# A change to a kernel

A Trainium2 kernel in raw Bass. Each change is traced through the code before it is run; then its result is given, and at the end why.

## The inputs

The reference program's inputs, by name, type and shape:

~~~text
x: float32 [2048, 128]
adj: float32 [2048, 2048]
L0_gnn_W: float32 [128, 128]
L0_gnn_bias: float32 [128]
L0_gnn_b: float32 [1]
L0_ffn_gate_w: float32 [128, 16]
L0_ffn_gate_b: float32 [16]
L0_ffn_w1: float32 [16, 128, 256]
L0_ffn_w2: float32 [16, 128, 256]
L0_ffn_w3: float32 [16, 256, 128]
L1_gnn_W1: float32 [64, 128]
L1_gnn_W2: float32 [64, 64]
L1_gnn_W3: float32 [64, 128]
L1_gnn_U1: float32 [2, 128, 128]
L1_gnn_U2: float32 [2, 128, 128]
L1_gnn_ln_g: float32 [128]
L1_gnn_ln_b: float32 [128]
L1_ffn_Wr: float32 [128, 8]
L1_ffn_br: float32 [8]
L1_ffn_W1: float32 [8, 128, 256]
L1_ffn_b1: float32 [8, 256]
L1_ffn_W2: float32 [8, 256, 128]
L1_ffn_b2: float32 [8, 128]
L1_ffn_gamma: float32 [128]
L1_ffn_beta: float32 [128]
~~~

## The kernel

This version passes the check below. Parts that the changes do not touch are left out, as marked.

~~~python
import math
from contextlib import ExitStack
import concourse.bass as bass
from concourse import mybir
ALU = mybir.AluOpType
ACT = mybir.ActivationFunctionType
F32 = mybir.dt.float32
BF16 = mybir.dt.bfloat16
I32 = mybir.dt.int32
U32 = mybir.dt.uint32
AX_X = mybir.AxisListType.X
P = 128
N = 2048
D = 128
NT = N // P
CH = 512
NC = N // CH
TPC = CH // P
# ... lines 19 to 21 left out
        self.eng, self.sem, self.base, self.n = eng, sem, 0, 0
# ... lines 23 to 32 left out
        self.base = i * per + self.outer
# ... lines 34 to 36 left out
        self.base, self.n = 0, self.outer + times * self.per
def bcast(ap, shape):
    return ap.to_broadcast(shape)
def build(nc, x, adj, L0_gnn_W, L0_gnn_bias, L0_gnn_b, L0_ffn_gate_w, L0_ffn_gate_b, L0_ffn_w1,
# ... lines 41 to 43 left out
    with ExitStack() as ctx:
        def sb(name, shape, dt=F32):
            return ctx.enter_context(nc.sbuf_tensor(name, shape, dt))
        def sem(name):
            return ctx.enter_context(nc.semaphore(name))
        adjT = sb("adjT", [P, NT, N], BF16)
        big = sb("big", [P, 16384])
        res = sb("res", [P, NT, D])
        xn = sb("xn", [P, NT, D])
        xnT = sb("xnT", [P, N])
# ... lines 54 to 59 left out
        ident = sb("ident", [P, P])
        identb = sb("identb", [P, P], BF16)
        ones = sb("ones", [P, P])
        hacc = sb("hacc", [P, NT, D])
# ... lines 64 to 67 left out
        bank = ctx.enter_context(nc.psum_tensor("bank", [P, 8, CH], F32))
# ... lines 69 to 87 left out
        def inv_std(ch, ts=slice(0, NT)):
            inv_root(ch, rstd[:, ts], var[:, ts], newt[:, ts])
        def mean_var(ch, ts=slice(0, NT), eps=LN_EPS):
# ... lines 91 to 98 left out
        def transpose_in(pe, src, ready, value, done, banks=(4, 5, 6, 7)):
# ... lines 100 to 154 left out
        parts = sb("parts", [P, 3, NT, D], BF16)
# ... lines 156 to 215 left out
        with nc.Block() as block:
# ... lines 217 to 252 left out
            def _(pool):
# ... lines 254 to 263 left out
                for m in (ident, identb):
                    nc.gpsimd.affine_select(out=m[:, :], in_=m[:, :], compare_op=ALU.not_equal, fill=1.0, base=0,
                                            pattern=[[-1, P]], channel_multiplier=1).then_inc(identities, 1)
# ... lines 267 to 276 left out
                nc.gpsimd.affine_select(out=upper, in_=ones[:, :], compare_op=ALU.is_gt, fill=0.0, base=0,
                                        pattern=[[1, P]], channel_multiplier=-1).then_inc(b_upper, 1)
# ... lines 279 to 636 left out
            def _(pe):
# ... lines 638 to 656 left out
                def score(q):
# ... lines 658 to 662 left out
                    for k in range(2):
                        jt = 2 * p + k
# ... lines 665 to 667 left out
                def gather(q):
# ... lines 669 to 676 left out
                    for k in range(2):
                        jt = 2 * p + k
# ... lines 679 to 816 left out
        STEPS = L1_gnn_U1.shape[0]
        TOP_P = 0.9
        G = 2
        NG = NT // G
        GW = G * P
        NSEG = (8, 16)
        ROUNDS = (4, 5)
# ... lines 824 to 831 left out
        (prob, mk, MT) = carve(2 * G * N, G * N, NT * GW)
        prob = prob.rearrange("p (b s n) -> p b s n", b=2, s=G)
        mk = mk.rearrange("p (s n) -> p s n", s=G)
        raw = prob[:, 1, 0, 0:P]
        raw1 = prob[:, 1, 0, P:2 * P]
# ... lines 837 to 847 stand in the diff
        UT = sb("UT", [P, 2 * STEPS, D])
# ... lines 849 to 853 left out
        top = sb("top", [P, G, 8 * max(ROUNDS)])
# ... lines 855 to 860 left out
        bt = sb("bt", [P, 13, G])
        (B_R1, B_S1, B_R2, B_S2, B_T2, B_TB, B_TB1, B_TG, B_Y, B_B, B_C, B_U, B_V) = range(13)
# ... lines 863 to 865 left out
        iota8 = sb("iota8", [P, 8])
# ... lines 867 to 872 stand in the diff
            return st[:, k, :]
        def S1(k, s):
            return st[:, k, s:s + 1]
        def names(prefix, *n):
            return [sem(prefix + "_" + x) for x in n]
        (c_ld, c_ldg, c_wt, c_wt_out, c_xn, c_xT, c_xT_v, c_xT_a, c_kk, c_kk_v, c_kk_a, c_qq, c_qq_v, c_qq_a, c_id,
# ... lines 879 to 893 stand in the diff
        w1all = kk[:, 0:ED * HD].rearrange("p (e h) -> p e h", e=ED)
        w2all = qq[:, 0:ED * HCD * D].rearrange("p (e k) -> p e k", e=ED)
        b2all = hacc[:, 0:ED, :]
# ... lines 897 to 899 left out
        r8 = hacc[:, ED + 5, 0:80].rearrange("p (k e) -> p k e", k=10)
        meanb = hacc[:, ED + 6, :]
# ... lines 902 to 906 left out
        y = mk[:, 0, :].rearrange("p (t d) -> p t d", t=NT)
        lnu = mk[:, 1, :].rearrange("p (t d) -> p t d", t=NT)
        (LG, MX, EX8, RW, LD, M8, SC) = range(7)
# ... lines 910 to 917 stand in the diff
        XB = (0, 1, 2, 3, 4)
        def chunk_of(ap, c):
            return ap[:, c * CH:(c + 1) * CH]
        def tile_of(ap, t):
            return ap[:, t * P:(t + 1) * P]
        with nc.Block() as block:
            @block.sync
            def _(sp):
# ... lines 926 to 946 left out
                sp.dma_start(wr, L1_ffn_Wr).then_inc(d_ld, 16)
                sp.dma_start(brb, bcast(L1_ffn_br.rearrange("(a n) -> a n", a=1), [P, ED])).then_inc(d_ld, 16)
                for c in range(NC):
                    sp.wait_ge(d_out, c + 1)
                    sp.dma_start(out.rearrange("(t p) d -> p t d", p=P)[:, c * TPC:(c + 1) * TPC, :],
                                 res[:, c * TPC:(c + 1) * TPC, :]).then_inc(d_store, 16)
                sp.wait_ge(d_store, 16 * NC)
# ... lines 954 to 966 stand in the diff
                    return bt[:, k, s:s + 1]
                def BI(k, s):
                    return bt[:, k, s:s + 1].bitcast(I32)
                def after_first(g, s):
                    b = g % 2
                    pool.wait_ge(tried, 4 * g + s + 1)
# ... lines 973 to 1011 left out
            def _(dve):
                ch = Chain(dve, cch_v)
                def since(v):
                    dve.wait_ge(cch_v, v)
                def op(ins):
                    ch.mark(ins)
                    return ch.n
# ... lines 1019 to 1030 left out
                def take_qq(n, c):
                    dve.wait_ge(c_qq, n * NC + c + 1)
                    nc.vector.tensor_copy(chunk_of(qq, c), bank[:, QB[n][c], :]).then_inc(c_qq_v, 1)
                take_xT(0, 0)
                take_xT(0, 2)
                for v in (ch.n,):
                    since(v)
                op(nc.vector.reciprocal(rinv[:, :], rinv[:, :]))
                take_kk(0, 1)
# ... lines 1040 to 1054 stand in the diff
                        dve.wait_ge(l_done, 4 * T + 4)
                        v = op(nc.vector.max(rm8[:, :], bank[:, 0:4, :].rearrange("p b n -> p (b n)")))
                    else:
                        for c in range(NC):
                            dve.wait_ge(l_done, 4 * T + c + 1)
# ... lines 1060 to 1067 left out
                def exact(b):
# ... lines 1069 to 1090 left out
                    for s in range(G):
# ... lines 1092 to 1100 left out
                        dve.drain()
                        nc.vector.scalar_tensor_tensor(out=ranks, in0=p_, scalar=v_, in1=p_, op0=ALU.is_gt,
                                                       op1=ALU.mult)
                        dve.drain()
                        nc.vector.tensor_tensor(m_, m_, ranks, ALU.add)
# ... lines 1106 to 1128 stand in the diff
                    b, gg = g % 2, n * NG + g
                    R8 = 8 * ROUNDS[n]
# ... lines 1131 to 1149 stand in the diff
                        op(nc.vector.tensor_scalar(S(FH), Z[:, b, :], -TOP_P, None, ALU.mult))
                    fh = ch.n
# ... lines 1152 to 1174 left out
                    since(v)
                    vV = op(nc.vector.tensor_reduce(S(V_), TV, AX_X, ALU.min))
                    if n == 0 and g + 1 < NG:
# ... lines 1178 to 1183 stand in the diff
                                out=tv[:, s, 0:R8], in0=top[:, s, 0:R8], scalar=S1(V_, s), in1=cum[:, s, 0:R8],
                                op0=ALU.is_equal, op1=ALU.mult, accum_out=S1(EX, s)))
# ... lines 1186 to 1196 left out
                        for s in range(G):
                            since(e[s])
                            op(nc.vector.match_replace(mk[:, s, :N // 2 - 1:-1], eq8[:, 1, s, :],
                                                       prob[:, b, s, :N // 2 - 1:-1], 0.0))
                            since(f[s])
# ... lines 1202 to 1207 stand in the diff
                    for s in range(G):
                        if n:
                            since(e[s])
# ... lines 1211 to 1214 left out
                    nc.vector.scalar_tensor_tensor(out=fl[:, 0:G], in0=Z[:, b, :], scalar=TOP_P * (1 - SLACK),
                                                   in1=S(SM), op0=ALU.mult, op1=ALU.is_gt).then_inc(flags_up, 1)
                    v = op(nc.vector.tensor_tensor(S(F_), S(SM), S(V_), ALU.subtract))
                    since(v)
                    nc.vector.scalar_tensor_tensor(out=fl[:, G:2 * G], in0=Z[:, b, :], scalar=TOP_P * (1 + SLACK),
# ... lines 1220 to 1227 stand in the diff
                    bad = dve.value_load(any4i[0:1, gg:gg + 1], min_val=0, max_val=P)
                    with dve.If(bad > 0):
                        if gg:
                            dve.wait_ge(pv_done, G * gg)
                        exact(b)
                    dve.sem_inc(m_ready, 1)
                    v = op(nc.vector.scalar_tensor_tensor(out=S(EM), in0=Z[:, b, :], scalar=1e-12, in1=S(SM),
                                                          op0=ALU.mult, op1=ALU.max))
# ... lines 1236 to 1245 stand in the diff
                dve.wait_ge(c_xT, n * NC + NC)
                nc.vector.tensor_copy(xnT[:, N - CH:N - GW], bank[:, LAST[0], 0:GW]).then_inc(c_xT_v, 1)
                dve.wait_ge(c_kk, n * NC + NC)
                nc.vector.tensor_copy(kk[:, N - CH:N - GW], bank[:, LAST[0], 0:GW]).then_inc(c_kk_v, 1)
# ... lines 1250 to 1252 left out
                def quad(v, p):
                    return v[:, p * TPC:(p + 1) * TPC, :]
                def psum_quad(b):
# ... lines 1256 to 1306 stand in the diff
                        stats_of(g - 2)
                stats_of(NG - 2)
                ch.sync()
                dve.wait_ge(c_ldg, 32)
                dve.wait_ge(c_resb, NT)
                dve.wait_ge(tq_done, 2 * NG * 4 * G)
                def two_norms(ts):
# ... lines 1314 to 1329 left out
                    for t in tiles:
# ... lines 1331 to 1337 stand in the diff
                dve.wait_ge(d_xT_out, NC + 1)
                ch.link(nc.vector.tensor_reduce(one[15], sums4, AX_X, ALU.add))
                nc.vector.tensor_scalar(meanb, ones[:, :], one[15], 1.0 / N, ALU.mult, ALU.mult).then_inc(d_meanb, 1)
                dve.wait_ge(d_ld, 96)
                dve.wait_ge(d_lg, 1)
                ch.link(nc.vector.tensor_tensor(r8[:, LG, :], bank[:, 0, 8:8 + ED], brb, ALU.add))
                ch.link(nc.vector.max(r8[:, MX, :], r8[:, LG, :]))
                nc.vector.tensor_scalar(one[0], r8[:, MX, 0:1], -1.0, None, ALU.mult).then_inc(d_nm, 1)
                dve.wait_ge(d_ex, 1)
                ch.link(nc.vector.reciprocal(one[2], one[1]))
                ch.link(nc.vector.tensor_scalar(r8[:, RW, :], r8[:, EX8, :], one[2], None, ALU.mult))
                ch.link(nc.vector.tensor_scalar(r8[:, LD, :], r8[:, RW, :], float(N), CAPACITY, ALU.mult, ALU.max))
                ch.link(nc.vector.reciprocal(r8[:, SC, :], r8[:, LD, :]))
# ... lines 1351 to 1358 stand in the diff
                v = op(nc.vector.max_index(idx8[:, :], r8[:, M8, :], r8[:, EX8, :]))
                nc.vector.tensor_tensor(one[6], r8[:, M8, 1:2], r8[:, M8, 0:1], ALU.subtract).then_inc(d_top, 1)
                since(v)
                dve.wait_ge(d_ldw, 32)
# ... lines 1363 to 1403 left out
            def _(act):
# ... lines 1405 to 1418 left out
                def take_kk(n, c):
                    act.wait_ge(c_kk, n * NC + c + 1)
                    nc.scalar.activation(chunk_of(kk, c), bank[:, KB[n][c], :], ACT.Copy).then_inc(c_kk_a, 1)
                def take_qq(n, c):
                    act.wait_ge(c_qq, n * NC + c + 1)
                    nc.scalar.activation(chunk_of(qq, c), bank[:, QB[n][c], :], ACT.Copy).then_inc(c_qq_a, 1)
                take_xT(0, 1)
                take_xT(0, 3)
                take_kk(0, 0)
# ... lines 1428 to 1435 stand in the diff
                    if gg >= 2:
                        act.wait_ge(f_ready, gg - 1)
                    if n == 0:
                        nc.scalar.activation(cand[:, b, s, :], cand[:, b, s, :], ACT.Exp, bias=negm[:, b, s:s + 1])
                    nc.scalar.activation(prob[:, b, s, :], bank[:, 0:4, :].rearrange("p b n -> p (b n)"), ACT.Exp,
                                         bias=negm[:, b, s:s + 1], accum_out=Z[:, b, s:s + 1]).then_inc(p_ready, 1)
                def below(g, s, k):
                    b, gg = g % 2, NG + g
# ... lines 1444 to 1456 left out
                def copy_MT(n, g, k):
                    gg = n * NG + g
                    s, q = divmod(k, 4)
                    act.wait_ge(tq_done, gg * 4 * G + k + 1)
                    if k == 0 and gg:
                        act.wait_ge(pv_done, G * gg)
# ... lines 1463 to 1492 stand in the diff
                        take_pv(g - 1)
# ... lines 1494 to 1500 left out
                nc.scalar.activation(xnT[:, N - GW:N], bank[:, LAST[1], 0:GW], ACT.Copy).then_inc(c_xT_a, 1)
                act.wait_ge(c_kk, NC + NC + 1)
                nc.scalar.activation(kk[:, N - GW:N], bank[:, LAST[1], 0:GW], ACT.Copy).then_inc(c_kk_a, 1)
# ... lines 1504 to 1514 stand in the diff
                    take_u(p)
                below(0, 1, 0)
                below(0, 0, 1)
                below(0, 1, 1)
# ... lines 1519 to 1533 stand in the diff
                                         accum_out=sums4[:, i:i + 1]).then_inc(d_xT_out, 1)
# ... lines 1535 to 1543 stand in the diff
                for c in range(NC):
                    for u in range(2 * HCD):
                        v = c * 2 * HCD + u
                        act.wait_ge(d_h, v + 1)
                        if u == 0 and c >= 2:
                            act.wait_ge(d_y, c - 1)
# ... lines 1550 to 1552 left out
            def _(pe):
# ... lines 1554 to 1575 left out
                def logits(n, g, s, ready=None):
                    T = (n * NG + g) * G + s
                    if T:
                        pe.wait_ge(p_ready, T)
                    for c in range(NC):
                        if ready:
                            ready(c)
                        lo = 64 * (c % 2)
# ... lines 1584 to 1610 stand in the diff
                        s, q = divmod(k, 4)
                        if k == 0:
                            pe.wait_ge(m_ready, gg + 1)
                        if gg or k >= 2:
                            pe.wait_ge(mt_out, gg * 4 * G + k - 1)
                        for j in range(4):
                            jt = 4 * q + j
                            mm = nc.tensor.transpose(bank[:, 5 + q % 2, j * P:(j + 1) * P],
                                                     mk[:, s, jt * P:(jt + 1) * P], ident[:, :])
                        mm.then_inc(tq_done, 1)
                def pv(n, g, s):
                    gg = n * NG + g
                    pe.wait_ge(mt_out, gg * 4 * G + 4 * (s + 1))
                    if s == 0:
# ... lines 1625 to 1631 stand in the diff
                    for jt in range(NT):
                        mm = nc.tensor.matmul(bank[:, 7, s * P:(s + 1) * P], MT[:, jt, s * P:(s + 1) * P],
                                              src[:, jt, :], start=(jt == 0), stop=(jt == NT - 1))
                    mm.then_inc(pv_done, 1)
# ... lines 1636 to 1641 stand in the diff
                    turn_x(0, c)
# ... lines 1643 to 1647 left out
                def ready0(c):
                    if c == 0:
                        pe.wait_ge(c_qq_v, 1)
# ... lines 1651 to 1659 stand in the diff
                    if g + 1 < NG:
# ... lines 1661 to 1663 left out
                    if g == NG - 1:
                        pe.wait_ge(p_ready, NG * G)
                        for c in range(3):
                            pe.wait_ge(xa_out, (c + 1) * TPC)
                            turn_x(1, c)
                    if g:
# ... lines 1670 to 1681 stand in the diff
                            make_kk(1, c)
                        pe.wait_ge(c_kk_a, 2 + 1)
                        make_qq(1, 0)
                pe.wait_ge(xa_out, NT)
# ... lines 1686 to 1697 left out
                def ready1(c):
                    if c == 0:
                        pe.wait_ge(c_qq_a, 2 + 1)
# ... lines 1701 to 1747 stand in the diff
                    for t in range(a, e):
                        pe.wait_ge(d_xn, t + 1)
                        mm = nc.tensor.transpose(bank[:, XB[i], (t - a) * P:(t - a + 1) * P], h[:, t, :], ident[:, :])
                    mm.then_inc(d_xT, 1)
                pe.wait_ge(d_xT_out, NC + 1)
                pe.wait_ge(d_ld, 96)
# ... lines 1754 to 1791 left out
~~~

## The check

Each version is built for the chip and then run in the instruction-level simulator with its race detector on. The run must end, and the outputs must be finite and agree with the reference within bounds. A version can fail by a data race, a semaphore race, a deadlock, NaN or inf, wrong values, a read of memory that it has not written, or a refusal by the build. The simulator fills memory that was never written with NaN and refuses most reads of bytes that still belong to an earlier tile.

## Change 1, to the kernel above

~~~diff
--- before.py
+++ after.py
@@ -837,11 +837,10 @@
         raw2 = prob[:, 1, 0, 2 * P:3 * P]
         rawU = prob[:, 0, 0, 0:2 * STEPS * D].rearrange("p (k d) -> p k d", k=2 * STEPS)
         ranks = MT[:, 0:N]
-        r1s = MT[:, 0:CH].rearrange("p (t d) -> p t d", t=TPC)
+        r1s = MT[:, 0:2 * CH].rearrange("p (b n) -> p b n", b=2)
         MT = MT.rearrange("p (j i) -> p j i", j=NT)
         low = hacc[:, :, :].rearrange("p t d -> p (t d)")
         h = xn
-        xfT = hacc[:, :, :].rearrange("p t d -> p (t d)")
         I8 = mybir.dt.int8
         waste0 = mk[:, 0, :].bitcast(I8).rearrange("p (s k n) -> p s k n", s=G, k=2)
         waste1 = xnT[:, :].bitcast(I8).rearrange("p (s k n) -> p s k n", s=G, k=2)
@@ -867,6 +866,7 @@
         cand2 = sb("cand2", [P, G, 128])
         fsc = sb("fsc", [P, 2, G])
         rinv = sb("rinv", [P, NT])
+        negb = sb("negb", [P, P], BF16)
         lng = sb("lng", [P, D])
         any4i = sb("any4i", [P, 2 * NG], I32)
         def S(k):
@@ -879,15 +879,25 @@
          c_resb, cch_v) = names(
             "c", "ld", "ldg", "wt", "wt_out", "xn", "xT", "xT_v", "xT_a", "kk", "kk_v", "kk_a", "qq", "qq_v", "qq_a",
             "id", "resb", "ch_v")
-        (l_done, nm_ready, p_ready, m_ready, f_ready, flags_up, flags_sum, tq_done, mt_out, pv_done, rx_done, xf_out,
-         xa_out, split_p, split_r, split_done, tried, found, u_done, u_act, u_dve, u_dvy, add_done) = names(
+        (l_done, nm_ready, p_ready, m_ready, f_ready, flags_up, flags_sum, tq_done, mt_out, pv_done, rx_done, rx_added,
+         xa_out, ab_done, ab_rest, ab_part, ab_mid, ab_fin, w_done, sp_done, sp_part, tried, found, u_done, u_act, u_dve,
+         add_done) = names(
             "c", "l_done", "nm_ready", "p_ready", "m_ready", "f_ready", "flags_up", "flags_sum", "tq_done", "mt_out",
-            "pv_done", "rx_done", "xf_out", "xa_out", "split_p", "split_r", "split_done", "tried", "found", "u_done",
-            "u_act", "u_dve", "u_dvy", "add_done")
+            "pv_done", "rx_done", "rx_added", "xa_out", "ab_done", "ab_rest", "ab_part", "ab_mid",
+            "ab_fin", "w_done", "sp_done", "sp_part",
+            "tried", "found", "u_done", "u_act", "u_dve", "add_done")
         KB = ((4, 5, 6, 7), (0, 1, 2, 3))
         QB = ((0, 1, 2, 3), (0, 4, 5, 6))
         LAST = (3, 7)
-        UX, UY = (7, 5), (4, 6)
+        UB = (7, 5, 6)
+        WB = ((6, 4), (4, 7))
+        RB = (4, 7)
+        RXG = (2, 2, 3, 3, 4, 4, 5, 5)
+        def ab_of(q):
+            b = 4 + 2 * (q % 2)
+            return bank[:, b:b + 2, :].rearrange("p b (t k d) -> p (b t) k d", t=2, k=STEPS)
+        def rows4(v):
+            return v.rearrange("p (t d) -> p t d", t=TPC)
         ED, HD = L1_ffn_W1.shape[0], L1_ffn_W1.shape[2]
         HCD = HD // P
         CAPACITY = float(math.ceil(N * 1.25 / ED))
@@ -910,8 +920,8 @@
         idx8 = sb("idx8", [P, 8], U32)
         sums4 = r8[:, 8, 2:2 + NC + 1]
         one = [r8[:, 7 + k // 8, k % 8:k % 8 + 1] for k in range(24)]
-        (d_ld, d_ldw, d_xn, d_xT, d_xT_out, d_meanb, d_lg, d_nm, d_ex, d_nm2, d_ex2, d_top, d_e21, d_w1, d_w2, d_h, d_hid, d_y,
-         d_out, d_store) = names("d", "ld", "ldw", "xn", "xT", "xT_out", "meanb", "lg", "nm", "ex", "nm2", "ex2", "top",
+        (d_ld, d_ldw, d_xn, d_xT, d_xT_out, d_meanb, d_lg, d_nm, d_ex, d_top, d_e21, d_w1, d_w2, d_h, d_hid, d_y,
+         d_out, d_store) = names("d", "ld", "ldw", "xn", "xT", "xT_out", "meanb", "lg", "nm", "ex", "top",
                                  "e21", "w1", "w2", "h", "hid", "y", "out", "store")
         FIRST_TILES = (NG - 1) * G
         XS = [(0, 4), (4, 8), (8, 12), (12, FIRST_TILES), (FIRST_TILES, NT)]
@@ -954,13 +964,17 @@
             @block.gpsimd
             def _(pool):
                 nc.gpsimd.memset(first[:, :], 2.0 ** FIRST)
+                nc.gpsimd.memset(negb[:, :], 0.0)
+                pool.drain()
+                nc.gpsimd.affine_select(out=negb[:, :], in_=negb[:, :], compare_op=ALU.not_equal, fill=-1.0, base=0,
+                                        pattern=[[-1, P]], channel_multiplier=1).then_inc(c_id, 1)
                 for k in range(8):
                     nc.gpsimd.memset(iota8[:, k:k + 1], float(k))
+                pool.wait_ge(c_ldg, 32)
+                pool.wait_ge(c_xn, NT)
                 for t in range(NT):
                     d = adjT[:, t, t * P:(t + 1) * P]
                     nc.gpsimd.tensor_tensor(d, d, identb[:, :], ALU.add).then_inc(c_id, 1)
-                pool.wait_ge(c_ldg, 32)
-                pool.wait_ge(c_xn, NT)
                 for t in range(NT):
                     nc.gpsimd.tensor_tensor(res[:, t, :], res[:, t, :], lnb[:, :], ALU.add).then_inc(c_resb, 1)
                 def B(k, s):
@@ -1040,15 +1054,18 @@
                 take_qq(0, 0)
                 take_kk(0, 3)
                 take_qq(0, 2)
-                def split():
-                    dve.wait_ge(split_p, 1)
-                    nc.vector.tensor_tensor(r3(xfT), h[:, :, :], parts[:, 0, :, :], ALU.subtract).then_inc(split_r, 1)
-                def split2():
-                    dve.wait_ge(split_p, 2)
-                    nc.vector.tensor_tensor(parts[:, 2, :, :], r3(xfT), parts[:, 1, :, :], ALU.subtract
-                                            ).then_inc(split_done, 1)
-                def r3(v):
-                    return v[:, :].rearrange("p (t d) -> p t d", t=NT)
+                def flat_parts(j, q):
+                    return parts[:, j, q * TPC:(q + 1) * TPC, :].rearrange("p t d -> p (t d)")
+                def rest(q):
+                    dve.wait_ge(ab_part, 2 * q + 2)
+                    nc.vector.tensor_tensor(rows4(r1s[:, q % 2, :]), ab_of(q)[:, :, 1, :], parts[:, 0, q * TPC:(q + 1) * TPC, :],
+                                            ALU.subtract
+                                            ).then_inc(ab_rest, 1)
+                def third(q):
+                    dve.wait_ge(ab_mid, q + 1)
+                    dve.wait_ge(ab_rest, q + 1)
+                    nc.vector.tensor_tensor(flat_parts(2, q), r1s[:, q % 2, :], flat_parts(1, q), ALU.subtract
+                                            ).then_inc(ab_fin, 1)
                 def row_max(n, g, s):
                     b, T = g % 2, (n * NG + g) * G + s
                     if n:
@@ -1106,23 +1123,37 @@
                         dve.drain()
                     nc.vector.tensor_tensor(S(SM), S(SM), S(F_), ALU.add)
                     dve.drain()
-                def add_up(g):
+                def add_pv(g):
                     gg = NG + g
                     dve.wait_ge(f_ready, gg + 1)
                     dve.wait_ge(pv_done, G * (gg + 1))
-                    dve.wait_ge(rx_done, gg + 1)
-                    for s in range(G):
-                        v = op(nc.vector.scalar_tensor_tensor(
-                            out=h[:, g * G + s, :], in0=bank[:, 4, s * P:(s + 1) * P],
-                            scalar=rinv[:, g * G + s:g * G + s + 1], in1=h[:, g * G + s, :], op0=ALU.mult, op1=ALU.add))
-                    since(v)
+                    if RXG[g] <= g:
+                        dve.wait_ge(rx_added, G * (g + 1))
                     for s in range(G):
                         nc.vector.scalar_tensor_tensor(
                             out=h[:, g * G + s, :], in0=bank[:, 7, s * P:(s + 1) * P],
                             scalar=fsc[:, g % 2, s:s + 1], in1=h[:, g * G + s, :], op0=ALU.mult, op1=ALU.add
                             ).then_inc(add_done, 1)
+                def add_rx(g):
+                    dve.wait_ge(rx_done, NG + g + 1)
+                    if RXG[g] > g:
+                        dve.wait_ge(add_done, G * (g + 1))
+                    for s in range(G):
+                        t = g * G + s
+                        nc.vector.scalar_tensor_tensor(out=h[:, t, :], in0=bank[:, 4, s * P:(s + 1) * P],
+                                                       scalar=rinv[:, t:t + 1], in1=h[:, t, :], op0=ALU.mult,
+                                                       op1=ALU.add).then_inc(rx_added, 1)
+                def take_w(g):
+                    dve.wait_ge(rx_done, g + 1)
+                    dve.wait_ge(ab_part, 2 * NC)
+                    for s in range(G):
+                        t = g * G + s
+                        nc.vector.scalar_tensor_tensor(out=hacc[:, t, :], in0=bank[:, RB[g % 2], s * P:(s + 1) * P],
+                                                       scalar=rinv[:, t:t + 1], in1=hacc[:, t, :],
+                                                       op0=ALU.mult, op1=ALU.add).then_inc(w_done, 1)
                 def stats_of(g):
                     dve.wait_ge(add_done, G * (g + 1))
+                    dve.wait_ge(rx_added, G * (g + 1))
                     for s in range(G):
                         op(nc.vector.bn_stats(stats[:, g * G + s, :], h[:, g * G + s, :]))
                 def group(n, g):
@@ -1131,19 +1162,27 @@
                     SEG = N // NSEG[n]
                     cg = cand1 if n else cand[:, b, :, :]
                     dve.wait_ge(p_ready, gg * G + G)
+                    lowg = low
+                    if n and g == 0:
+                        lowg = mk[:, 1, :]
+                        dve.wait_ge(tq_done, gg * 4 * G)
+                    if n and g == 1:
+                        dve.wait_ge(sp_done, 12)
                     if n:
                         for s in range(G):
                             dve.wait_ge(found, 4 * g + 2 + s + 1)
                             if s:
                                 since(vc)
                             v = op(nc.vector.scalar_tensor_tensor(
-                                out=low, in0=prob[:, b, s, :], scalar=bt[:, B_TB + b, s:s + 1], in1=prob[:, b, s, :],
+                                out=lowg, in0=prob[:, b, s, :], scalar=bt[:, B_TB + b, s:s + 1], in1=prob[:, b, s, :],
                                 op0=ALU.is_le, op1=ALU.mult, accum_out=S1(Q_, s)))
                             since(v)
                             for j in range(NSEG[n]):
-                                vc = op(nc.vector.max(cg[:, s, 8 * j:8 * j + 8], low[:, j * SEG:(j + 1) * SEG]))
+                                vc = op(nc.vector.max(cg[:, s, 8 * j:8 * j + 8], lowg[:, j * SEG:(j + 1) * SEG]))
                             if s == 0 and g + 1 < NG:
                                 row_max(n, g + 1, 1)
+                            if g == 0:
+                                take_w(3 + s)
                         op(nc.vector.scalar_tensor_tensor(out=S(FH), in0=Z[:, b, :], scalar=1.0 - TOP_P, in1=S(Q_),
                                                           op0=ALU.mult, op1=ALU.subtract))
                     else:
@@ -1178,6 +1217,11 @@
                         row_max(n, g + 1, 1)
                     since(vV)
                     dve.wait_ge(tq_done, gg * 4 * G)
+                    if n and g == 0:
+                        take_w(5)
+                    for k in range(0, NG, 2):
+                        if n and RXG[k] == g:
+                            add_rx(k)
                     if n:
                         for s in range(G):
                             v = op(nc.vector.scalar_tensor_tensor(
@@ -1202,6 +1246,8 @@
                             e[s] = op(nc.vector.match_replace(mk[:, s, N // 2 - 1::-1], eq8[:, 0, s, :],
                                                               prob[:, b, s, N // 2 - 1::-1], 0.0))
                         src = mk
+                        if g == 0:
+                            take_w(6)
                     else:
                         src = prob[:, b, :, :]
                         e = [0] * G
@@ -1220,8 +1266,13 @@
                                                    in1=S(F_), op0=ALU.mult, op1=ALU.is_le).then_inc(flags_up, 1)
                     if g + 2 < NG:
                         row_max(n, g + 2, 0)
+                    if n and g == 0:
+                        take_w(7)
                     if n and g:
-                        add_up(g - 1)
+                        add_pv(g - 1)
+                        for k in range(1, NG, 2):
+                            if RXG[k] == g:
+                                add_rx(k)
                     dve.wait_ge(flags_sum, gg + 1)
                     v = op(nc.vector.tensor_reduce(any4i[0:1, gg:gg + 1], bank[0:1, 5, 0:2 * G], AX_X, ALU.max))
                     since(v)
@@ -1236,10 +1287,15 @@
                     since(v)
                     nc.vector.reciprocal(fsc[:, b, :], S(EM)).then_inc(f_ready, 1)
                 row_max(0, 0, 0)
-                split()
+                rest(0)
                 row_max(0, 0, 1)
-                split2()
+                third(0)
+                rest(1)
                 row_max(0, 1, 0)
+                third(1)
+                for q in range(2, NC):
+                    rest(q)
+                    third(q)
                 for g in range(NG):
                     group(0, g)
                 n = 1
@@ -1256,51 +1312,18 @@
                     return bank[:, b, :].rearrange("p (t d) -> p t d", t=TPC)
                 def xa_quad(p):
                     dve.wait_ge(u_done, 2 * p + 1)
-                    nc.vector.tensor_tensor(quad(h, p), quad(h, p), psum_quad(UX[p % 2]), ALU.add).then_inc(u_dve, 1)
-                def xf_quad(p):
-                    q = NC + p
-                    x4, y4 = psum_quad(UX[q % 2]), psum_quad(UY[q % 2])
-                    dve.wait_ge(u_done, 2 * q + 2)
-                    dve.wait_ge(u_dve, p + 1)
-                    for i in range(TPC):
-                        t = p * TPC + i
-                        v = op(nc.vector.tensor_scalar(parts[:, 0, t, :], y4[:, i, :], rinv[:, t:t + 1], None, ALU.mult))
-                    for i in range(TPC):
-                        t = p * TPC + i
-                        w = nc.vector.scalar_tensor_tensor(out=h[:, t, :], in0=x4[:, i, :], scalar=rinv[:, t:t + 1],
-                                                           in1=h[:, t, :], op0=ALU.mult, op1=ALU.add)
-                        if i == TPC - 1:
-                            w.then_inc(u_dve, 1)
-                        else:
-                            op(w)
-                    since(v)
-                    for i in range(TPC):
-                        t = p * TPC + i
-                        w = nc.vector.scalar_tensor_tensor(out=r1s[:, i, :], in0=y4[:, i, :], scalar=rinv[:, t:t + 1],
-                                                           in1=parts[:, 0, t, :], op0=ALU.mult, op1=ALU.subtract)
-                        if i == TPC - 1:
-                            w.then_inc(u_dvy, 1)
-                        else:
-                            op(w)
-                    since(ch.n)
-                    dve.wait_ge(u_dvy, p + 1)
-                    v = op(nc.vector.tensor_copy(quad(parts[:, 1, :, :], p), r1s[:, :, :]))
-                    since(v)
-                    w = nc.vector.tensor_tensor(quad(parts[:, 2, :, :], p), r1s[:, :, :], quad(parts[:, 1, :, :], p),
-                                                ALU.subtract)
-                    if p == NC - 1:
-                        w.then_inc(split_done, 1)
-                    else:
-                        op(w)
+                    nc.vector.tensor_tensor(quad(h, p), quad(h, p), psum_quad(UB[2 * p % 3]), ALU.add).then_inc(u_dve, 1)
                 for p in range(2):
                     xa_quad(p)
+                dve.wait_ge(c_id, NT + 1)
+                take_w(0)
                 row_max(n, 0, 1)
                 for p in range(2, NC):
                     xa_quad(p)
+                take_w(1)
                 row_max(n, 1, 0)
-                for p in range(NC):
-                    xf_quad(p)
-                dve.wait_ge(u_dve, 2 * NC)
+                take_w(2)
+                dve.wait_ge(u_dve, NC)
                 for g in range(NG):
                     group(n, g)
                     if g >= 2:
@@ -1331,7 +1354,7 @@
                         nc.vector.tensor_scalar(h[:, t, :], res[:, t, :], mean[:, t:t + 1], rstd[:, t:t + 1],
                                                 ALU.subtract, ALU.mult).then_inc(d_xn, 1)
                 two_norms(slice(0, FIRST_TILES))
-                add_up(NG - 1)
+                add_pv(NG - 1)
                 stats_of(NG - 1)
                 ch.sync()
                 two_norms(slice(FIRST_TILES, NT))
@@ -1351,8 +1374,8 @@
                 ch.link(nc.vector.tensor_scalar(r8[:, SC, :], r8[:, SC, :], CAPACITY, 1.0, ALU.mult, ALU.min))
                 ch.link(nc.vector.tensor_tensor(r8[:, RW, :], r8[:, RW, :], r8[:, SC, :], ALU.mult))
                 ch.link(nc.vector.max(r8[:, MX, :], r8[:, RW, :]))
-                nc.vector.tensor_scalar(one[3], r8[:, MX, 0:1], -1.0, None, ALU.mult).then_inc(d_nm2, 1)
-                dve.wait_ge(d_ex2, 1)
+                nc.vector.tensor_scalar(one[3], r8[:, MX, 0:1], -1.0, None, ALU.mult).then_inc(d_nm, 1)
+                dve.wait_ge(d_ex, 2)
                 ch.link(nc.vector.reciprocal(one[5], one[4]))
                 ch.link(nc.vector.tensor_scalar(r8[:, EX8, :], r8[:, EX8, :], one[5], None, ALU.mult))
                 ch.link(nc.vector.max(r8[:, M8, :], r8[:, EX8, :]))
@@ -1428,8 +1451,6 @@
                 take_qq(0, 1)
                 take_kk(0, 2)
                 take_qq(0, 3)
-                act.wait_ge(c_xn, NT)
-                nc.scalar.activation(parts[:, 0, :, :], h[:, :, :], ACT.Copy).then_inc(split_p, 1)
                 def exp(n, g, s):
                     b, gg = g % 2, n * NG + g
                     act.wait_ge(nm_ready, gg * G + s + 1)
@@ -1463,30 +1484,47 @@
                     nc.scalar.activation(MT[:, 4 * q:4 * q + 4, s * P:(s + 1) * P],
                                          bank[:, 5 + q % 2, :].rearrange("p (j i) -> p j i", j=4),
                                          ACT.Copy).then_inc(mt_out, 1)
-                def take_rx(g):
-                    act.wait_ge(rx_done, g + 1)
-                    if g == 0:
-                        act.wait_ge(split_done, 1)
-                    nc.scalar.activation(xfT[:, g * GW:(g + 1) * GW], bank[:, 4, 0:GW], ACT.Copy).then_inc(xf_out, 1)
+                def take_ab(q):
+                    act.wait_ge(ab_done, q + 1)
+                    nc.scalar.activation(hacc[:, q * TPC:(q + 1) * TPC, :], ab_of(q)[:, :, 0, :], ACT.Copy
+                                         ).then_inc(ab_part, 1)
+                    nc.scalar.activation(parts[:, 0, q * TPC:(q + 1) * TPC, :], ab_of(q)[:, :, 1, :], ACT.Copy
+                                         ).then_inc(ab_part, 1)
+                def second(q):
+                    act.wait_ge(ab_rest, q + 1)
+                    nc.scalar.activation(parts[:, 1, q * TPC:(q + 1) * TPC, :].rearrange("p t d -> p (t d)"),
+                                         r1s[:, q % 2, :], ACT.Copy).then_inc(ab_mid, 1)
+                def take_part(half, j):
+                    if half == 0 and j == 0:
+                        act.wait_ge(rx_done, NG)
+                    for i in range(2):
+                        q = 2 * half + i
+                        act.wait_ge(sp_done, 6 * half + 2 * j + i + 1)
+                        nc.scalar.activation(parts[:, j, q * TPC:(q + 1) * TPC, :].rearrange("p t d -> p (t d)"),
+                                             bank[:, WB[half][i], :], ACT.Copy).then_inc(sp_part, 1)
                 def take_pv(g):
                     act.wait_ge(pv_done, G * (g + 1))
                     act.wait_ge(f_ready, g + 1)
                     for s in range(G):
                         nc.scalar.activation(xa2[:, g * G + s, :], bank[:, 7, s * P:(s + 1) * P], ACT.Copy,
                                              scale=fsc[:, g % 2, s:s + 1]).then_inc(xa_out, 1)
+                take_ab(0)
                 exp(0, 0, 0)
-                act.wait_ge(split_r, 1)
-                nc.scalar.activation(parts[:, 1, :, :], xfT[:, :].rearrange("p (t d) -> p t d", t=NT), ACT.Copy
-                                     ).then_inc(split_p, 1)
+                take_ab(1)
+                second(0)
                 exp(0, 0, 1)
+                take_ab(2)
+                second(1)
                 for g in range(NG + 1):
                     if g + 1 < NG:
                         exp(0, g + 1, 0)
                     if g:
                         for k in range(4 * G):
                             copy_MT(0, g - 1, k)
-                    if g < NG:
-                        take_rx(g)
+                    if g == 0:
+                        take_ab(3)
+                        second(2)
+                        second(3)
                     if g + 1 < NG:
                         exp(0, g + 1, 1)
                     if g:
@@ -1504,11 +1542,12 @@
                 def take_u(p):
                     act.wait_ge(u_done, 2 * p + 2)
                     nc.scalar.activation(xa2[:, p * TPC:(p + 1) * TPC, :],
-                                         bank[:, UY[p % 2], :].rearrange("p (t d) -> p t d", t=TPC), ACT.Copy
+                                         bank[:, UB[(2 * p + 1) % 3], :].rearrange("p (t d) -> p t d", t=TPC), ACT.Copy
                                          ).then_inc(u_act, 1)
                 exp(1, 0, 0)
                 for p in range(2):
                     take_u(p)
+                act.wait_ge(c_id, NT + 1)
                 below(0, 0, 0)
                 exp(1, 0, 1)
                 for p in range(2, NC):
@@ -1519,15 +1558,23 @@
                 for g in range(NG + 1):
                     if g + 1 < NG:
                         exp(1, g + 1, 0)
+                    if g == 1:
+                        take_part(1, 0)
                     if g:
                         for k in range(4 * G):
                             copy_MT(1, g - 1, k)
+                            if g == 1 and k == 1:
+                                take_part(1, 1)
+                                take_part(1, 2)
                     if g + 1 < NG:
                         below(g + 1, 0, 0)
                         exp(1, g + 1, 1)
                         below(g + 1, 1, 0)
                         below(g + 1, 0, 1)
                         below(g + 1, 1, 1)
+                    if g == 0:
+                        for j in range(3):
+                            take_part(0, j)
                 for i, (a, e) in enumerate(XS):
                     act.wait_ge(d_xT, i + 1)
                     nc.scalar.activation(xnT[:, a * P:e * P], bank[:, XB[i], 0:(e - a) * P], ACT.Copy,
@@ -1535,9 +1582,9 @@
                 act.wait_ge(d_nm, 1)
                 nc.scalar.activation(r8[:, EX8, :], r8[:, LG, :], ACT.Exp, bias=one[0], accum_out=one[1]
                                      ).then_inc(d_ex, 1)
-                act.wait_ge(d_nm2, 1)
+                act.wait_ge(d_nm, 2)
                 nc.scalar.activation(r8[:, EX8, :], r8[:, RW, :], ACT.Exp, bias=one[3], accum_out=one[4]
-                                     ).then_inc(d_ex2, 1)
+                                     ).then_inc(d_ex, 1)
                 act.wait_ge(d_top, 1)
                 nc.scalar.activation(one[7], one[6], ACT.Exp).then_inc(d_e21, 1)
                 act.wait_ge(d_w1, 4)
@@ -1584,27 +1631,58 @@
                         nc.tensor.matmul(bank[:, c, :], qq[lo:lo + DA, (g * G + s) * P:(g * G + s + 1) * P],
                                          kk[lo:lo + DA, c * CH:(c + 1) * CH], start=True, stop=True
                                          ).then_inc(l_done, 1)
-                def rx(n, g):
-                    pe.wait_ge(split_done, n + 1)
-                    if n == 0:
-                        pe.wait_ge(c_id, NT)
-                        if g:
-                            pe.wait_ge(xf_out, g)
+                def rx(w, g):
+                    if w == 0 and g == 0:
+                        pe.wait_ge(c_id, NT + 1)
+                        pe.wait_ge(ab_fin, NC)
+                        pe.wait_ge(c_qq_v, 2 + 1)
+                    if w and g == 0:
+                        pe.wait_ge(sp_part, 12)
+                    if w == 0 and g == 1:
+                        pe.wait_ge(u_dve, NC)
+                    if w and g:
+                        pe.wait_ge(rx_added, G * g)
+                    if w == 0 and g >= 2:
+                        pe.wait_ge(w_done, G * (g - 1))
+                    b = 4 if w else RB[g % 2]
+                    for s in range(G):
+                        t = g * G + s
                         for jt in range(NT):
                             for k in range(3):
-                                mm = nc.tensor.matmul(bank[:, 4, 0:GW], parts[:, k, jt, :],
-                                                      adjT[:, jt, g * GW:(g + 1) * GW],
-                                                      start=(jt == 0 and k == 0), stop=(jt == NT - 1 and k == 2))
-                    else:
-                        pe.wait_ge(add_done, G * g)
-                        for s in range(G):
-                            t = g * G + s
-                            for jt in range(NT):
-                                for k in range(3):
-                                    mm = nc.tensor.matmul(bank[:, 4, s * P:(s + 1) * P],
-                                                          adjT[:, jt, t * P:(t + 1) * P], parts[:, k, jt, :],
-                                                          start=(jt == 0 and k == 0), stop=(jt == NT - 1 and k == 2))
+                                mm = nc.tensor.matmul(bank[:, b, s * P:(s + 1) * P], adjT[:, jt, t * P:(t + 1) * P],
+                                                      parts[:, k, jt, :], start=(jt == 0 and k == 0),
+                                                      stop=(jt == NT - 1 and k == 2))
                     mm.then_inc(rx_done, 1)
+                def make_ab(q):
+                    if q >= 2:
+                        pe.wait_ge(ab_rest, q - 1)
+                    b = 4 + 2 * (q % 2)
+                    for i in range(TPC):
+                        o = (i % 2) * STEPS * D
+                        mm = nc.tensor.matmul(bank[:, b + i // 2, o:o + STEPS * D], tile_of(xnT, q * TPC + i),
+                                              UT[:, 0:STEPS, :].rearrange("p k d -> p (k d)"), start=True, stop=True)
+                    mm.then_inc(ab_done, 1)
+                def less_w(half, j):
+                    if j == 0:
+                        pe.wait_ge(w_done, NT if half else NT - G)
+                        pe.wait_ge(u_act, NC)
+                        pe.wait_ge(u_dve, NC)
+                        if half:
+                            pe.wait_ge(sp_part, 6)
+                        else:
+                            pe.wait_ge(c_id, NT + 1)
+                    for i in range(2):
+                        q = 2 * half + i
+                        if j:
+                            pe.wait_ge(sp_part, 6 * half + 2 * (j - 1) + i + 1)
+                        mm = nc.tensor.matmul(bank[:, WB[half][i], :], ident[:, :],
+                                              hacc[:, q * TPC:(q + 1) * TPC, :].rearrange("p t d -> p (t d)"), start=True,
+                                              stop=(j == 0))
+                        for k in range(j):
+                            mm = nc.tensor.matmul(bank[:, WB[half][i], :], negb[:, :],
+                                                  parts[:, k, q * TPC:(q + 1) * TPC, :].rearrange("p t d -> p (t d)"),
+                                                  start=False, stop=(k == j - 1))
+                        mm.then_inc(sp_done, 1)
                 def turn_mk(n, g, ks):
                     gg = n * NG + g
                     for k in ks:
@@ -1625,7 +1703,7 @@
                         if n == 0 and g:
                             pe.wait_ge(xa_out, G * g)
                         if n and g == 0:
-                            pe.wait_ge(u_act, NC)
+                            pe.wait_ge(sp_part, 12)
                         if n and g:
                             pe.wait_ge(add_done, G * g)
                     src = xa2 if n else h
@@ -1636,6 +1714,8 @@
                 def flag_sum(gg):
                     pe.wait_ge(flags_up, 2 * (gg + 1))
                     pe.wait_ge(mt_out, gg * 4 * G)
+                    if gg == NG:
+                        pe.wait_ge(u_act, NC)
                     nc.tensor.matmul(bank[0:1, 5, 0:2 * G], ones[:, 0:1], fl[:, :], start=True, stop=True
                                      ).then_inc(flags_sum, 1)
                 for c in range(NC):
@@ -1651,9 +1731,12 @@
                     pe.wait_ge(c_kk_v if c % 2 else c_kk_a, c // 2 + 1)
                     pe.wait_ge(c_qq_a if c % 2 else c_qq_v, c // 2 + 1)
                 logits(0, 0, 0, ready0)
+                make_ab(0)
+                make_ab(1)
                 logits(0, 0, 1)
+                make_ab(2)
                 logits(0, 1, 0)
-                rx(0, 0)
+                make_ab(3)
                 for g in range(NG + 1):
                     if g:
                         turn_mk(0, g - 1, range(2))
@@ -1670,12 +1753,10 @@
                         pv(0, g - 1, 0)
                     if g + 2 < NG:
                         logits(0, g + 2, 0)
+                    if g < NG:
+                        flag_sum(g)
                     if g:
                         pv(0, g - 1, 1)
-                    if g < NG:
-                        flag_sum(g)
-                    if g + 1 < NG:
-                        rx(0, g + 1)
                     if g == NG - 1:
                         for c in range(3):
                             pe.wait_ge(c_xT_a, 2 + c + 1)
@@ -1701,47 +1782,63 @@
                     pe.wait_ge(c_kk_a, 2 + c + 1)
                     if c == 3:
                         pe.wait_ge(c_kk_v, 2 + 1)
-                def u_quad(q):
-                    xa, p = q < NC, q % NC
-                    for k, banks in enumerate((UX, UY)):
-                        if q < 2:
-                            pe.wait_ge(c_qq_v, 2 + 3 if q else 2 + 1)
-                        elif k == 0 or q - 2 >= NC:
-                            pe.wait_ge(u_dvy if k else u_dve, q - 1 - (NC if k else 0))
+                def u_quad(p):
+                    for k in range(2):
+                        j = 2 * p + k
+                        if j < 3:
+                            pe.wait_ge(c_qq_v, 2 + 1 + j)
+                        elif k:
+                            pe.wait_ge(u_dve, (j - 3) // 2 + 1)
                         else:
-                            pe.wait_ge(u_act, q - 1)
+                            pe.wait_ge(u_act, (j - 3) // 2 + 1)
                         for i in range(TPC):
-                            mm = nc.tensor.matmul(bank[:, banks[q % 2], i * P:(i + 1) * P],
-                                                  tile_of(xnT if xa else xfT, p * TPC + i),
-                                                  UT[:, (STEPS if xa else 0) + k, :], start=True, stop=True)
+                            mm = nc.tensor.matmul(bank[:, UB[j % 3], i * P:(i + 1) * P], tile_of(xnT, p * TPC + i),
+                                                  UT[:, STEPS + k, :], start=True, stop=True)
                         mm.then_inc(u_done, 1)
                 logits(1, 0, 0, ready1)
-                for q in range(2):
-                    u_quad(q)
+                for p in range(2):
+                    u_quad(p)
+                rx(0, 0)
                 logits(1, 0, 1)
-                for q in range(2, NC):
-                    u_quad(q)
+                for p in range(2, NC):
+                    u_quad(p)
+                rx(0, 1)
                 logits(1, 1, 0)
-                for q in range(NC, 2 * NC):
-                    u_quad(q)
+                rx(0, 2)
                 for g in range(NG + 1):
-                    if g == NG:
-                        rx(1, g - 1)
                     if g:
                         turn_mk(1, g - 1, range(2))
+                    if g == 1:
+                        less_w(1, 1)
                     if g + 1 < NG:
                         logits(1, g + 1, 1)
+                    if g == 1:
+                        less_w(1, 2)
                     if g:
                         turn_mk(1, g - 1, range(2, 8))
-                        if g < NG:
-                            rx(1, g - 1)
+                        for k in range(0, NG, 2):
+                            if RXG[k] == g:
+                                rx(1, k)
                         pv(1, g - 1, 0)
+                    if g == 0:
+                        for k in range(3, 6):
+                            rx(0, k)
                     if g + 2 < NG:
                         logits(1, g + 2, 0)
+                    if g == 0:
+                        for k in range(6, NG):
+                            rx(0, k)
+                        for j in range(3):
+                            less_w(0, j)
                     if g:
                         pv(1, g - 1, 1)
+                    for k in range(1, NG, 2):
+                        if RXG[k] == g:
+                            rx(1, k)
                     if g < NG:
                         flag_sum(NG + g)
+                    if g == 0:
+                        less_w(1, 0)
                 for i, (a, e) in enumerate(XS):
                     if i == len(XS) - 1:
                         pe.wait_ge(add_done, NT)
~~~

### Trace

1. The diff, in order.
 - `r1s` becomes two 512-column buffers in `MT`; the `xfT` alias of `hacc` goes.
 - `negb` is added: [P,128] bf16, 256 bytes per partition.
 - The semaphores are renamed. `UB`, `WB`, `RB`, `RXG`, `ab_of` and `rows4` are new. `d_nm2`/`d_ex2` fold into `d_nm`/`d_ex`.
 - Pool builds `negb` (first `c_id` increment), and the `c_ldg`/`c_xn` waits move ahead of the `adjT` diagonal adds.
 - DVE: `split`/`split2` become `rest`/`third`; `add_up` splits into `add_pv` and `add_rx`; `take_w` is new; `lowg` replaces `low`; `xf_quad` goes.
 - ACT: `take_ab`, `second` and `take_part` replace `take_rx` and the split copies.
 - PE: `make_ab` and `less_w` are new, `rx` is rewritten, `u_quad` uses three banks, and the loops are reordered.

2. Folded semaphores. DVE raises `d_nm` to 1, then waits `d_ex` 1, then raises `d_nm` to 2 and waits `d_ex` 2. ACT mirrors this one for one. Each value has one possible producer, so this closes.

3. `c_id`. Pool's `affine_select` adds 1 and the sixteen adds bring it to 17. Every new wait is `NT + 1` = 17, the full count. `negb` is written by memset, then `pool.drain()`, then the select. The Trainium skill's GPSIMD page warns that consecutive Pool instructions are no barrier between cores; the drain stands between these two.

4. `make_ab` banks. `ab_of(0)` is banks 4-5 and `ab_of(1)` banks 6-7. With STEPS = 2 and D = 128 each bank holds t=2, k=2, d=128 = 512 columns. Could these collide with the `kk` results in `KB[0]` = 4..7? `ready0` waits `c_kk_a`/`c_kk_v` for all four chunks first. `make_ab(2)` waits `ab_rest` 1. `rest(0)` itself waited `ab_part` 2, so both ACT reads of banks 4-5 are over. Which wait covers `UT` before this earlier use stands in left-out lines.

5. Start-up order. ACT runs `take_ab(0)`, exp(0,0,0), `take_ab(1)`, `second(0)`, exp(0,0,1), `take_ab(2)`, `second(1)`. DVE runs `rest(0)`, row_max, `third(0)`, `rest(1)`, row_max, `third(1)`, and then q = 2, 3. `third(1)` needs `ab_mid` 2, which needs `take_ab(2)`, which needs `make_ab(2)`, which needs only `ab_rest` 1. `third(2)` needs `second(2)`, after `take_ab(3)`; `make_ab(3)` needs `ab_rest` 2. No cycle. Reuse of `r1s[0]` at q = 2 follows `third(0)`, which waited on ACT's `second(0)`.

6. `u_quad` banks 7, 5, 6. j=3 (bank 7) waits `u_dve` 1, the reader of j=0. j=4 (bank 5) waits `u_act` 1, the reader of j=1. j=6 waits `u_act` 2, and j=7 waits `u_dve` 3. Each is the previous user of that bank. `rx(0,1)` on bank 7 waits `u_dve` 4, the reader of j=6. Closed.

7. `rx(0,g)` and `take_w`. `rx(0,2)` waits `w_done` 2, from `take_w(0)`. `rx(0,5)` waits 8, from `take_w(3)` inside group(1,0). `rx(0,7)` waits 12, from `take_w(5)`. `take_w(6)` needs `rx(0,6)`, behind `logits(1,2,0)`, behind exp(1,1,1), whose row_max(1,1,1) comes before `take_w(3)`. No cycle in the printed lines.

8. `less_w`. Half 0 uses banks 6 and 4; `w_done` 14 covers `take_w(6)` on bank 4. Half 1 uses banks 4 and 7; `w_done` 16 covers bank 7 and `sp_part` 6 covers bank 4. `sp_done` ends at 2·3·2 = 12, the value group(1,1) awaits before writing `low` over `hacc`. group(1,0) uses `mk[:, 1, :]` after `tq_done` 64. Closed.

9. `rx(1,k)` on PE with `RXG = (2, 2, 3, 3, 4, 4, 5, 5)`. Even k run after `turn_mk` and odd k late in the same g, so the order is 0, 1, 2, 3, and so on. `rx(1,k)` waits `rx_added` 2k. On PE this agrees with `add_rx`, provided DVE reaches it.

10. `add_rx` on DVE. Its guard is `if RXG[g] > g: dve.wait_ge(add_done, G * (g + 1))`. `add_done` is raised only by `add_pv`, two increments per call. `add_pv(g - 1)` runs inside group(1,g), after `row_max(n, g + 2, 0)`. The even-k calls of `add_rx` stand earlier in the same group, right after `dve.wait_ge(tq_done, gg * 4 * G)`. Is the awaited count always there already?
 - group(1,1): no k has RXG 1. `add_pv(0)` makes `add_done` 2.
 - group(1,2): `add_rx(0)` in the middle; RXG[0] = 2 > 0, so it waits 2, met. Then `add_pv(1)` makes 4. `add_rx(1)` comes after it and waits 4, met.
 - group(1,3): `add_rx(2)` in the middle; RXG[2] = 3 > 2, so it waits `G * 3` = 6. Only `add_pv(0)` and `add_pv(1)` have run, so the value is 4. The missing two come from `add_pv(2)`, which group(1,3) issues later on this same queue.

11. Can anything else supply the 6? The other printed `add_pv` call is `add_pv(NG - 1)`, after all the groups, also on DVE. PE only waits on `add_done`, and ACT does not use it. The wait carries no condition on data, since `RXG`, `G` and k are build-time constants. The Trainium skill's PSUM page states that the VectorE queue is strict FIFO, so `add_pv(2)` cannot pass the blocked wait. DVE stops there for ever, and PE and ACT then stall for its results.

12. For the rest: k = 4 has RXG 4, so `RXG[g] > g` is false and `add_pv(4)` waits `rx_added` 10 instead, which `add_rx(4)` in group(1,4) supplies; k = 6 behaves likewise. Only k = 2 is caught.

13. Ranking. The self-wait of DVE in group(1,3), `add_done` 6 against a reachable 4, is met on every schedule. No earlier fault was found in the races, banks or operands traced. The unseen `UT` wait carries no verdict. The forecast is a hang in the second layer.

Verdict before the run: it deadlocks (chance of passing: 3 in 100).

### Result

The version deadlocked.

~~~text
DeadlockException: Deadlock detected!
simulate(): machine quiescent with 54 timeline(s) still parked — deadlock:
  core 0 I-12025: parked on SemWait { wait: SyncWait { sync_type: semaphore, id: 222, ant_name: Some("c_rx_added"), wait_mode: sem_ge_imm, wait_value: Some(6), wait_reg: None }, receive_overhead_ns: 29 }
  core 0 I-120
~~~

## Trying a fix

Steps 10 and 11 found it. The cut message's `c_rx_added` 6 is PE's `rx(1, 3)`, starved because `add_rx(2)` awaits `add_done` 6. Both guards must follow DVE's issue order: even k precedes `add_pv(k)` when `RXG[k] <= k + 1`. Delaying k = 2 would reverse PE's rx order.

~~~diff
--- before.py
+++ after.py
@@ -1128,5 +1128,5 @@
                     dve.wait_ge(f_ready, gg + 1)
                     dve.wait_ge(pv_done, G * (gg + 1))
-                    if RXG[g] <= g:
+                    if RXG[g] <= g + 1 - g % 2:
                         dve.wait_ge(rx_added, G * (g + 1))
                     for s in range(G):
@@ -1137,5 +1137,5 @@
                 def add_rx(g):
                     dve.wait_ge(rx_done, NG + g + 1)
-                    if RXG[g] > g:
+                    if RXG[g] > g + 1 - g % 2:
                         dve.wait_ge(add_done, G * (g + 1))
                     for s in range(G):
~~~

Only g = 2 changes side: `add_rx(2)` drops its wait, and `add_pv(2)` awaits `rx_added` 6, already issued before it. The two updates of `h` stay ordered, and `rx(1, 3)` gets its 6. For g = 0 and 1 the `add_done` wait remains; the others keep `rx_added`. No printed wait closes a new cycle. The risk is a race or wrong value in the later groups that the hang hid. Chance of passing: 84 in 100.

The patched version passed the check.

The run confirms that with the two guards following DVE's issue order for k = 2 the check passes; the patched version was not run on a chip. It cures the fault: `add_rx(2)` no longer waits, and `add_pv(2)` waits for the matching `rx_added` count instead, so the updates of `h` stay ordered. It gives up no part of the change. The two lines were tested together.

## Why change 1 failed

On one in-order queue, a wait may ask only for increments that are issued before it or that another engine supplies. The Trainium skill's PSUM page gives the strict FIFO of VectorE's queue; the code gives the order of the calls.

Before the change, `add_up` made both updates of a group in one call. `since(v)` stood between them, so no guard had to know which came first. A chip would hang too; this was not run.

The trace in hindsight. The forecast was right. Steps 10 and 11 decided it, and step 11 also foresaw that PE and ACT would stall for DVE's results, of which the printed park on `rx_added` is one case. Step 12's finding that k = 2 alone is caught agrees with the patched version, whose guards differ from the failing ones for that k only. Step 4 left the first load of `UT` to left-out lines; the patched version keeps that access, so the check does not object to it. The run showed no second fault.

To carry over. When a schedule table moves one of two mutually ordered updates on a single in-order engine, list for every table entry which call is issued first, including its place within an iteration, and check that the guard makes only the later one wait.
